# Deeper buffering of the value tiles with their row of ones in a pipelined attention and sign-weight FFN kernel

A Trainium2 kernel in raw Bass, reviewed for correctness before it was run.

## The reference

~~~python
import numpy as np
import jax
import jax.numpy as jnp
def _softmax(x, axis=-1):
    return jax.nn.softmax(x, axis=axis)
def _gelu(x):
    return jax.nn.gelu(x, approximate=True)
def _silu(x):
    return jax.nn.silu(x)
def _sigmoid(x):
    return jax.nn.sigmoid(x)
def _layernorm(x, axis=-1, eps=1e-05):
    m = jnp.mean(x, axis=axis, keepdims=True)
    v = jnp.var(x, axis=axis, keepdims=True)
    return (x - m) / jnp.sqrt(v + eps)
def _scatter_add(tgt, idx, src, axis=0):
    return tgt.at[idx].add(src)
def _segment_sum(src, seg, n):
    return jax.ops.segment_sum(src, seg, n)
kernel_name = 'mk_adaln_ffn_d1_seqx_r8_7691d2'
def setup_inputs(seed: int=0):
    np.random.seed(seed)
    _w = jnp.asarray
    def _rec_inputs():
        import jax
        import jax.numpy as jnp
        _rk = jax.random.key(seed)
        x = 7.22e-05 + 1 * jax.random.normal(jax.random.fold_in(_rk, 1), (16, 128, 256), jnp.float32)
        _lenS = 128 - jax.random.randint(jax.random.fold_in(_rk, 7), (16,), 0, max(1, 128 // 4) + 1, jnp.int32)
        _lenS2 = 128 - jax.random.randint(jax.random.fold_in(_rk, 8), (16,), 0, max(1, 128 // 4) + 1, jnp.int32)
        cond_2048 = jax.random.bernoulli(jax.random.fold_in(_rk, 11), 0.5063, (16, 256)).astype(jnp.float32)
        return (x, cond_2048)
    x, cond_2048 = _rec_inputs()
    def _L0_cond_setup():
        import jax, jax.numpy as jnp
        import numpy as np
        NH = 8
        NEG = -1e+30
        key = jax.random.key(seed)
        k1, k2, k3, k4 = jax.random.split(key, 4)
        B, D, T = (4, 128, 256)
        x = jax.random.normal(k1, (B, D, T), dtype=jnp.float32)
        mask = jax.random.randint(k2, (B, T), 0, 2).astype(jnp.float32)
        lim = float(np.sqrt(6.0 / (D + D)))
        Wq = jax.random.uniform(k3, (D, D), dtype=jnp.float32, minval=-lim, maxval=lim)
        Wo = jax.random.uniform(k4, (D, D), dtype=jnp.float32, minval=-lim, maxval=lim)
        return {'x': x, 'mask': mask, 'Wq': Wq, 'Wo': Wo}
    _L0_cond_all = _L0_cond_setup()
    _L0_cond_in = {k: v for k, v in _L0_cond_all.items() if k in ('Wq', 'Wo')}
    del _L0_cond_all
    def _L0_ffn_setup():
        import jax, jax.numpy as jnp
        import numpy as np
        @jax.custom_vjp
        def ste_sign(x):
            return jnp.sign(x)
        def _ste_fwd(x):
            return (jnp.sign(x), None)
        def _ste_bwd(_, g):
            return (g,)
        ste_sign.defvjp(_ste_fwd, _ste_bwd)
        D_MODEL = 256
        D_HIDDEN = 1024
        key = jax.random.key(seed)
        k_x, k_up, k_dn = jax.random.split(key, 3)
        x = jax.random.normal(k_x, (2, 256, D_MODEL), dtype=jnp.float32)
        up_weight = jax.random.normal(k_up, (D_HIDDEN, D_MODEL), dtype=jnp.float32) * 0.02
        down_weight = jax.random.normal(k_dn, (D_MODEL, D_HIDDEN), dtype=jnp.float32) * 0.02
        up_scale = jnp.ones((D_HIDDEN,), dtype=jnp.float32)
        down_scale = jnp.ones((D_MODEL,), dtype=jnp.float32)
        output_scale = jnp.ones((1,), dtype=jnp.float32)
        return {'x': x, 'up_weight': up_weight, 'down_weight': down_weight, 'up_scale': up_scale, 'down_scale': down_scale, 'output_scale': output_scale}
    _L0_ffn_all = _L0_ffn_setup()
    _L0_ffn_in = {k: v for k, v in _L0_ffn_all.items() if k in ('up_weight', 'down_weight', 'up_scale', 'down_scale', 'output_scale')}
    del _L0_ffn_all
    return {'x': x, 'cond_2048': cond_2048, 'L0_cond_Wq': _L0_cond_in['Wq'], 'L0_cond_Wo': _L0_cond_in['Wo'], 'L0_ffn_up_weight': _L0_ffn_in['up_weight'], 'L0_ffn_down_weight': _L0_ffn_in['down_weight'], 'L0_ffn_up_scale': _L0_ffn_in['up_scale'], 'L0_ffn_down_scale': _L0_ffn_in['down_scale'], 'L0_ffn_output_scale': _L0_ffn_in['output_scale']}
def reference(x, cond_2048, L0_cond_Wq, L0_cond_Wo, L0_ffn_up_weight, L0_ffn_down_weight, L0_ffn_up_scale, L0_ffn_down_scale, L0_ffn_output_scale):
    import jax
    import jax.numpy as jnp
    def _L0_cond_ref(x, mask, Wq, Wo):
        import jax, jax.numpy as jnp
        import numpy as np
        NH = 8
        NEG = -1e+30
        B, D, T = x.shape
        dk = D // NH
        scale = 1.0 / jnp.sqrt(jnp.asarray(dk, x.dtype))
        xt = jnp.transpose(x, (0, 2, 1))
        q = xt @ Wq.T
        qh = q.reshape(B, T, NH, dk).transpose(0, 2, 1, 3)
        scores = scale * jnp.einsum('bhqd,bhkd->bhqk', qh, qh)
        cmask = mask[:, None, None, :]
        rmask = mask[:, None, :, None]
        logits = (scores * cmask + (1.0 - cmask) * NEG) * rmask
        attn = jax.nn.softmax(logits, axis=-1)
        ctx = jnp.einsum('bhqk,bhkd->bhqd', attn, qh)
        ctx = ctx.transpose(0, 2, 1, 3).reshape(B, T, D)
        out = ctx @ Wo.T
        return jnp.transpose(out, (0, 2, 1))
    def _L0_ffn_ref(x, up_weight, down_weight, up_scale, down_scale, output_scale):
        import jax, jax.numpy as jnp
        import numpy as np
        @jax.custom_vjp
        def ste_sign(x):
            return jnp.sign(x)
        def _ste_fwd(x):
            return (jnp.sign(x), None)
        def _ste_bwd(_, g):
            return (g,)
        ste_sign.defvjp(_ste_fwd, _ste_bwd)
        D_MODEL = 256
        D_HIDDEN = 1024
        up_w = ste_sign(up_weight)
        down_w = ste_sign(down_weight)
        hidden = jnp.einsum('bsd,hd->bsh', x, up_w) * up_scale
        hidden = jax.nn.relu(hidden)
        out = jnp.einsum('bsh,dh->bsd', hidden, down_w) * down_scale
        return out * output_scale
    x = x + _L0_ffn_ref(_L0_cond_ref(x, cond_2048, L0_cond_Wq, L0_cond_Wo), L0_ffn_up_weight, L0_ffn_down_weight, L0_ffn_up_scale, L0_ffn_down_scale, L0_ffn_output_scale)
    return x
_drawn_inputs = setup_inputs
def setup_inputs(seed=0):
    import zlib
    import numpy as np
    out = dict(_drawn_inputs(seed))
    spreads = {'L0_ffn_up_scale': (1.0, 0.2), 'L0_ffn_down_scale': (1.0, 0.2)}
    factors = {}
    for name, (base, spread) in spreads.items():
        noise = np.random.default_rng([zlib.crc32(name.encode()), seed]).standard_normal(out[name].shape)
        drawn = base * np.exp(spread * noise) if base else spread * noise
        out[name] = jnp.asarray(drawn.astype(out[name].dtype))
    for name, factor in factors.items():
        out[name] = (out[name] * factor).astype(out[name].dtype)
    return out
~~~

## The kernel before

This version gave wrong values:

~~~text
output 0 (16, 128, 256): relative error 9.437e-01 (under 2e-2 is asked for); farthest at (3, 94, 228): -313.2288513183594 for 749.9029541015625
~~~

~~~python
from contextlib import ExitStack
import concourse.bass as bass
from concourse import mybir
F32 = mybir.dt.float32
F32R = mybir.dt.float32r
BF16 = mybir.dt.bfloat16
ACT = mybir.ActivationFunctionType
ALU = mybir.AluOpType
AX_X = mybir.AxisListType.X
B, D, T = 16, 128, 256
NH = 8
DK = D // NH
HID = 1024
P = 128
TT = T // P
HT = HID // P
HALF = NH // 2
SCALE = DK ** -0.5
NEG = -1e30 / SCALE
BLOCKS = 2 * T // 32
RING = 4
ROW_MID, ROW_HI, ROW_R, ROW_LO, ROW_NEG = 0, DK, 2 * DK, 2 * DK + 1, 3 * DK + 1
ROWS = 3 * DK + 2
K_MASKED = 6 * DK + 1
K_ALL = K_MASKED + 2
class Slot:
    def __init__(self, turn, j):
        self.turn, self.j = turn, j
        self.b = turn * RING + (2 + j)
        self.odd = j % 2 == 1
        self.pair = turn * 2 + j // 2
        self.pair_buf = (j // 2) % 2
    def batch(self, d):
        n = 2 + self.j + d
        return self.turn * RING + n, n % RING, self.turn + n // RING
def attention_ffn(nc, x, mask, wq_by_head, wq_by_dim, wo_t, up_t, down_t, up_scale, down_scale,
                  output_scale, out):
    parts = nc.dram_tensor("parts_dram", (B, ROWS, NH * T), BF16, kind="Internal").ap()
    ctx = ExitStack()
    with ctx:
        def sb(name, shape, dt=F32):
            return ctx.enter_context(nc.sbuf_tensor(name, shape, dt))
        def pb(name):
            return ctx.enter_context(nc.psum_tensor(name, [P, 512], F32))
        def sem(name):
            return ctx.enter_context(nc.semaphore(name))
        x_all = sb("x_all", [P, B, T])
        mask_all = sb("mask_all", [P, B, T])
        out_all = sb("out_all", [P, B, T])
        wq_h = sb("wq_h", [P, D])
        wq_d = sb("wq_d", [P, D])
        wo_pad = sb("wo_pad", [P, 2, D])
        up_raw = sb("up_raw", [P, TT, HID])
        down_raw = sb("down_raw", [P, HT, T])
        up_sign = sb("up_sign", [P, TT, HID], F32R)
        down_sign = sb("down_sign", [P, HT, T], F32R)
        up_sc = sb("up_sc", [P, HT])
        down_sc = sb("down_sc", [P, T])
        out_sc = sb("out_sc", [P, 1])
        out_scale = sb("out_scale", [P, T])
        ident = sb("ident", [P, P], BF16)
        mask16 = sb("mask16", [B, T])
        r16 = sb("r16", [B, T], BF16)
        neg16 = sb("neg16", [B, T], BF16)
        x_masked = [sb(f"x_masked{i}", [P, T]) for i in range(2)]
        x_copy = [sb(f"x_copy{i}", [P, T]) for i in range(2)]
        q_parts = [sb(f"q_parts{i}", [P, 3, T], BF16) for i in range(2)]
        q_rest = sb("q_rest", [P, T])
        key_stack = [sb(f"key_stack{i}", [P, NH, T], BF16) for i in range(RING)]
        query_stack = [sb(f"query_stack{i}", [P, NH, T], BF16) for i in range(RING)]
        v_ones = [sb(f"v_ones{i}", [P, TT, NH, 32]) for i in range(2)]
        maxima = sb("maxima", [P, 2, HALF, TT])
        neg_max = sb("neg_max", [P, 2, 2, HALF * TT], BF16)
        neg_max_rows = [sb(f"neg_max_rows{i}", [2 * HALF * TT, P], BF16) for i in range(2)]
        probs = sb("probs", [P, NH, TT * T])
        turned_context = sb("turned_context", [P, 2 * T])
        inverse_sums = sb("inverse_sums", [P, BLOCKS])
        normal_context = sb("normal_context", [P, 2 * T])
        context = sb("context", [P, 2, T])
        o_hi = [sb(f"o_hi{i}", [P, TT, 2, D], F32R) for i in range(2)]
        o_lo = [sb(f"o_lo{i}", [P, TT, 2, D], F32R) for i in range(2)]
        hidden = sb("hidden", [P, HT, 2 * D])
        hid_hi = sb("hid_hi", [P, HT, 2 * D], F32R)
        hid_lo = sb("hid_lo", [P, HT, 2 * D], F32R)
        ps_exp = [pb(f"ps_exp{i}") for i in range(2)]
        ps_max = [pb(f"ps_max{i}") for i in range(2)]
        ps_ctx = pb("ps_ctx")
        ps_proj = pb("ps_proj")
        ps_up = pb("ps_up")
        ps_down = pb("ps_down")
        ps_neg_max = ps_proj[0:2 * HALF * TT, 0:P // 2].bitcast(BF16)
        weights_loaded, wo_loaded = sem("weights_loaded"), sem("wo_loaded")
        x_first, x_rest = sem("x_first"), sem("x_rest")
        mask_loaded, mask_stored = sem("mask_loaded"), sem("mask_stored")
        ffn_loaded, scales_loaded = sem("ffn_loaded"), sem("scales_loaded")
        parts_stored = sem("parts_stored")
        stack_loaded = [sem(f"stack_loaded{i}") for i in range(RING)]
        max_loaded = [sem(f"max_loaded{i}") for i in range(2)]
        out_stored = sem("out_stored")
        zeroed, constants_set = sem("zeroed"), sem("constants_set")
        ident_zeroed, ident_made = sem("ident_zeroed"), sem("ident_made")
        x_masked_ready, x_prepared = sem("x_masked_ready"), sem("x_prepared")
        hid_lo_done, out_ready = sem("hid_lo_done"), sem("out_ready")
        projected, max_scored, exp_scored = sem("projected"), sem("max_scored"), sem("exp_scored")
        max_turned, attended, out_projected = sem("max_turned"), sem("attended"), sem("out_projected")
        up_done, down_done = sem("up_done"), sem("down_done")
        signs_made = sem("signs_made")
        q_hi_done, v_done, max_copied = sem("q_hi_done"), sem("v_done"), sem("max_copied")
        exp_done, o_hi_done, relu_done = sem("exp_done"), sem("o_hi_done"), sem("relu_done")
        mask_rows_made = sem("mask_rows_made")
        scale_made = sem("scale_made")
        q_rest_done, q_mid_done, q_lo_done = sem("q_rest_done"), sem("q_mid_done"), sem("q_lo_done")
        maxed, max_hi_done, max_split = sem("maxed"), sem("max_hi_done"), sem("max_split")
        context_turned, inverted, normalised = sem("context_turned"), sem("inverted"), sem("normalised")
        context_done, o_lo_done = sem("context_done"), sem("o_lo_done")
        hid_hi_done, scaled = sem("hid_hi_done"), sem("scaled")
        block = ctx.enter_context(nc.Block())
        def pipeline(engine, first, slot, last):
            first()
            for j in (-2, -1):
                slot(Slot(0, j), attends_before=j == -1, ffn=False, ahead1=True, ahead2=True)
            with engine.Fori(0, (B - RING) // RING) as turn:
                for j in range(RING):
                    slot(Slot(turn, j), attends_before=True, ffn=True, ahead1=True, ahead2=True)
            for j in (0, 1):
                slot(Slot((B - RING) // RING, j), attends_before=True, ffn=True, ahead1=j == 0, ahead2=False)
            last()
        @block.sync
        def _(sp):
            def load_parts(b, r):
                def rows(at, n, twice=False):
                    src = parts[b, at:at + n, :]
                    if twice:
                        src = bass.AP(src.tensor, src.offset, [[0, 2], [NH * T, n], [1, NH * T]])
                    return src
                key, query, done = key_stack[r], query_stack[r], stack_loaded[r]
                sp.dma_start(key[0:2 * DK, :, :], rows(ROW_MID, DK, True)).then_inc(done, 16)
                sp.dma_start(query[0:4 * DK, :, :], rows(ROW_MID, 2 * DK, True)).then_inc(done, 16)
                sp.dma_start(key[2 * DK:4 * DK, :, :], rows(ROW_HI, DK, True)).then_inc(done, 16)
                sp.dma_start(key[4 * DK:5 * DK, :, :], rows(ROW_HI, DK)).then_inc(done, 16)
                sp.dma_start(query[4 * DK:5 * DK, :, :], rows(ROW_LO, DK)).then_inc(done, 16)
                sp.dma_start(key[5 * DK:K_MASKED, :, :], rows(ROW_LO, DK + 1)).then_inc(done, 16)
                sp.dma_start(query[5 * DK:K_MASKED, :, :], rows(ROW_HI, DK + 1)).then_inc(done, 16)
            def store_parts(b, i):
                dst = parts[b, 0:2 * DK, :].rearrange("(s d) (h t) -> (d h) s t", s=2, h=NH)
                sp.wait_ge(q_hi_done, b + 1)
                sp.wait_ge(q_mid_done, b + 1)
                sp.dma_start(dst, q_parts[i][:, 0:2, :]).then_inc(parts_stored, 16)
                dst = parts[b, ROW_LO:ROW_LO + DK, :].rearrange("d (h t) -> (d h) t", h=NH)
                sp.wait_ge(q_lo_done, b + 1)
                sp.dma_start(dst, q_parts[i][:, 2, :]).then_inc(parts_stored, 16)
            def load_maxima(b, r, half):
                sp.wait_ge(max_copied, b * 2 + (half + 1))
                sp.dma_start(query_stack[r][K_MASKED:K_ALL, half * HALF:(half + 1) * HALF, :],
                             neg_max_rows[half][:, :]).then_inc(max_loaded[half], 16)
            def first():
                sp.dma_start(x_all[:, 0:2, :], x[0:2].rearrange("b p t -> p b t")).then_inc(x_first, 16)
                sp.dma_start(mask_all[:, 0:2, :], mask[0:2, :].partition_broadcast(P)).then_inc(x_first, 16)
                sp.dma_start(mask16[:, :], mask).then_inc(mask_loaded, 16)
                sp.dma_start(wq_h[:, :], wq_by_head).then_inc(weights_loaded, 16)
                sp.dma_start(wq_d[:, :], wq_by_dim).then_inc(weights_loaded, 16)
                sp.wait_ge(mask_rows_made, 1)
                for row, rows in ((ROW_R, r16), (ROW_NEG, neg16)):
                    for h in range(NH):
                        sp.dma_start(parts[:, row, h * T:(h + 1) * T], rows[:, :]).then_inc(mask_stored, 16)
                sp.wait_ge(mask_stored, 2 * NH * 16)
                for b in range(2):
                    store_parts(b, b)
                    sp.wait_ge(parts_stored, 32 * (b + 1))
                    if b == 0:
                        sp.wait_ge(constants_set, 1)
                    load_parts(b, b)
                sp.dma_start(x_all[:, 2:B, :], x[2:B].rearrange("b p t -> p b t")).then_inc(x_rest, 16)
                sp.dma_start(mask_all[:, 2:B, :], mask[2:B, :].partition_broadcast(P)).then_inc(x_rest, 16)
                load_maxima(0, 0, 0)
                sp.wait_ge(zeroed, 1)
                for j in range(HALF):
                    sp.dma_start(wo_pad[32 * j:32 * j + DK, :, :],
                                 wo_t.rearrange("(g j d) o -> j d g o", g=2, j=HALF)[j]).then_inc(wo_loaded, 16)
                sp.dma_start(up_raw[:, :, :], up_t.rearrange("(k p) n -> p k n", p=P)).then_inc(ffn_loaded, 16)
                sp.dma_start(down_raw[:, :, :], down_t.rearrange("(k p) n -> p k n", p=P)).then_inc(ffn_loaded, 16)
                sp.dma_start(up_sc[:, :], up_scale).then_inc(scales_loaded, 16)
                sp.dma_start(down_sc[:, :], down_scale.partition_broadcast(P)).then_inc(scales_loaded, 16)
                sp.dma_start(out_sc[:, :], output_scale.partition_broadcast(P)).then_inc(scales_loaded, 16)
            def store_out(pair):
                sp.wait_ge(out_ready, pair + 1)
                sp.dma_start(out[bass.ds(pair * 2, 2)].rearrange("b p t -> p b t"),
                             out_all[:, bass.ds(pair * 2, 2), :]).then_inc(out_stored, 16)
            def slot(s, attends_before, ffn, ahead1, ahead2):
                b, r, _ = s.batch(0)
                load_maxima(b, r, 1)
                if ahead2:
                    b2, r2, _ = s.batch(2)
                    store_parts(b2, r2 % 2)
                if ahead1:
                    b1, r1, _ = s.batch(1)
                    load_maxima(b1, r1, 0)
                if ahead2:
                    sp.wait_ge(parts_stored, b2 * 32 + 32)
                    load_parts(b2, r2)
                if ffn and s.odd:
                    store_out(s.pair)
            def last():
                store_out(B // 2 - 1)
                sp.wait_ge(out_stored, 16 * (B // 2))
            pipeline(sp, first, slot, last)
        @block.gpsimd
        def _(pool):
            def prepare(b, i):
                nc.gpsimd.tensor_tensor(x_masked[i][:, :], x_all[:, b, :], mask_all[:, b, :],
                                        ALU.mult).then_inc(x_masked_ready, 1)
                nc.gpsimd.tensor_copy(x_copy[i][:, :], x_all[:, b, :]).then_inc(x_prepared, 1)
            def first():
                pool.wait_ge(x_first, 32)
                for b in range(2):
                    prepare(b, b)
                nc.gpsimd.memset(ident[:, :], 0.0).then_inc(ident_zeroed, 1)
                pool.wait_ge(ident_zeroed, 1)
                nc.gpsimd.affine_select(out=ident[:, :], in_=ident[:, :], compare_op=ALU.not_equal, fill=1.0,
                                        base=0, pattern=[[-1, P]], channel_multiplier=1).then_inc(ident_made, 1)
                nc.gpsimd.memset(wo_pad[:, :, :], 0.0).then_inc(zeroed, 1)
                pool.wait_ge(x_rest, 32)
            def hid_low(pair, t):
                pool.wait_ge(hid_hi_done, pair * HT + (t + 1))
                nc.gpsimd.tensor_tensor(hid_lo[:, t, :], hidden[:, t, :], hid_hi[:, t, :],
                                        ALU.subtract).then_inc(hid_lo_done, 1)
            def residual(pair):
                pool.wait_ge(scaled, pair + 1)
                o = out_all[:, bass.ds(pair * 2, 2), :]
                nc.gpsimd.tensor_tensor(o, o, x_all[:, bass.ds(pair * 2, 2), :], ALU.add).then_inc(out_ready, 1)
            def slot(s, attends_before, ffn, ahead1, ahead2):
                if ahead2:
                    b2, r2, _ = s.batch(2)
                    pool.wait_ge(projected, b2 - 1)
                    prepare(b2, r2 % 2)
                if ffn:
                    for t in range(HALF):
                        hid_low(s.pair, t + (HALF if s.odd else 0))
                    if s.odd:
                        residual(s.pair)
            def last():
                for t in range(HT):
                    hid_low(B // 2 - 1, t)
                residual(B // 2 - 1)
            pipeline(pool, first, slot, last)
        @block.tensor
        def _(pe):
            def project(b, i, after_maxima):
                pe.wait_ge(x_masked_ready, b + 1)
                if after_maxima is not None:
                    pe.wait_ge(max_copied, after_maxima)
                nc.tensor.matmul(ps_proj[:, 0:T], wq_d[:, :], x_masked[i][:, :], start=True, stop=True)
                pe.wait_ge(x_prepared, b + 1)
                for t in range(TT):
                    mm = nc.tensor.matmul(ps_proj[:, T + t * D:T + (t + 1) * D], x_copy[i][:, t * P:(t + 1) * P],
                                          wq_h[:, :], start=True, stop=True)
                mm.then_inc(projected, 1)
            def score_max(b, r, uses, h):
                if h == 0:
                    pe.wait_ge(stack_loaded[r], uses * 112 + 112)
                if not (isinstance(b, int) and b == 0 and h < 2):
                    pe.wait_ge(maxed, b * NH + (h - 1))
                for t in range(TT):
                    mm = nc.tensor.matmul(ps_max[h % 2][:, t * T:(t + 1) * T],
                                          query_stack[r][0:K_MASKED, h, t * P:(t + 1) * P],
                                          key_stack[r][0:K_MASKED, h, :], start=True, stop=True)
                mm.then_inc(max_scored, 1)
            def score_exp(b, r, h):
                if h % HALF == 0:
                    pe.wait_ge(max_loaded[h // HALF], b * 16 + 16)
                if not (isinstance(b, int) and b == 0 and h < 2):
                    pe.wait_ge(exp_done, b * NH + (h - 1))
                for t in range(TT):
                    mm = nc.tensor.matmul(ps_exp[h % 2][:, t * T:(t + 1) * T],
                                          key_stack[r][0:K_ALL, h, t * P:(t + 1) * P],
                                          query_stack[r][0:K_ALL, h, :], start=True, stop=True)
                mm.then_inc(exp_scored, 1)
            def turn_maxima(b, half):
                pe.wait_ge(max_split, b * 2 + (half + 1))
                if half == 1:
                    pe.wait_ge(max_copied, b * 2 + 1)
                nc.tensor.transpose(ps_neg_max, neg_max[:, half, :, :].rearrange("p s c -> p (s c)"),
                                    ident[:, :]).then_inc(max_turned, 1)
            def attend(b, i, half):
                pe.wait_ge(exp_done, b * NH + (half + 1) * HALF)
                if half == 0:
                    pe.wait_ge(v_done, b + 1)
                for t in range(TT):
                    for j in range(HALF):
                        h = half * HALF + j
                        mm = nc.tensor.matmul(ps_ctx[32 * j:32 * j + 32, half * T:(half + 1) * T],
                                              v_ones[i][:, t, h, :], probs[:, h, t * T:(t + 1) * T],
                                              start=t == 0, stop=t == TT - 1)
                mm.then_inc(attended, 1)
            def project_out(b):
                pe.wait_ge(context_done, b + 1)
                for t in range(TT):
                    for g in range(2):
                        mm = nc.tensor.matmul(ps_ctx[:, t * D:(t + 1) * D], context[:, g, t * P:(t + 1) * P],
                                              wo_pad[:, g, :], start=g == 0, stop=g == 1)
                mm.then_inc(out_projected, 1)
            def up(pair, i, t):
                if t == 0:
                    pe.wait_ge(o_lo_done, pair * 2 + 2)
                else:
                    pe.wait_ge(relu_done, pair * HT + t)
                for n, (k, part) in enumerate((k, part) for k in range(TT) for part in (o_hi, o_lo)):
                    mm = nc.tensor.matmul(ps_up[:, 0:2 * D], up_sign[:, k, t * P:(t + 1) * P],
                                          part[i][:, k, :, :].rearrange("p b s -> p (b s)"),
                                          start=n == 0, stop=n == 2 * TT - 1)
                mm.then_inc(up_done, 1)
            def down(pair, bi, t):
                if bi == 0:
                    pe.wait_ge(hid_lo_done, pair * HT + (t + 1))
                for part in (hid_hi, hid_lo):
                    mm = nc.tensor.matmul(ps_down[:, bi * T:(bi + 1) * T], part[:, t, bi * D:(bi + 1) * D],
                                          down_sign[:, t, :], start=t == 0 and part is hid_hi,
                                          stop=t == HT - 1 and part is hid_lo)
                if bi == 1 and t == HT - 1:
                    mm.then_inc(down_done, 1)
            def first():
                pe.wait_ge(weights_loaded, 32)
                project(0, 0, None)
                pe.wait_ge(q_rest_done, 1)
                project(1, 1, None)
                pe.wait_ge(ident_made, 1)
                for h in range(NH):
                    score_max(0, 0, 0, h)
                    if h == 5:
                        pe.wait_ge(q_rest_done, 2)
                        turn_maxima(0, 0)
                pe.wait_ge(wo_loaded, 16 * HALF)
                pe.wait_ge(signs_made, 2)
            def slot(s, attends_before, ffn, ahead1, ahead2):
                b, r, uses = s.batch(0)
                for h in range(NH):
                    if h == 0:
                        turn_maxima(b, 1)
                    score_exp(b, r, h)
                    if ahead1:
                        b1, r1, uses1 = s.batch(1)
                        score_max(b1, r1, uses1, h)
                    if h == 0 and attends_before:
                        attend(b - 1, (r - 1) % 2, 1)
                    if h == 1 and ahead2:
                        b2, r2, _ = s.batch(2)
                        project(b2, r2 % 2, b * 2 + 2)
                    if h == 2 and attends_before:
                        project_out(b - 1)
                    if h == 5:
                        if attends_before:
                            pe.wait_ge(o_lo_done, b)
                        attend(b, r % 2, 0)
                    if h == 6 and ahead1:
                        if ahead2:
                            pe.wait_ge(q_rest_done, b2 + 1)
                        turn_maxima(b1, 0)
                    if ffn and not s.odd and h >= 4:
                        up(s.pair, s.pair_buf, h - 4)
                    if ffn and s.odd and h < 4:
                        up(s.pair, s.pair_buf, h + 4)
                    if ffn and s.odd and h >= 4:
                        for t in range(4):
                            down(s.pair, (h - 4) // 2, (h % 2) * 4 + t)
            def last():
                attend(B - 1, (B - 1) % 2, 1)
                project_out(B - 1)
                for t in range(HT):
                    up(B // 2 - 1, 1, t)
                for bi in range(2):
                    for t in range(HT):
                        down(B // 2 - 1, bi, t)
            pipeline(pe, first, slot, last)
        @block.scalar
        def _(act):
            def split_projection(b, i):
                act.wait_ge(projected, b + 1)
                if not (isinstance(b, int) and b < 2):
                    act.wait_ge(parts_stored, (b - 1) * 32)
                nc.scalar.copy(q_parts[i][:, 1, :], ps_proj[:, 0:T]).then_inc(q_hi_done, 1)
                nc.scalar.copy(v_ones[i][:, :, :, 0:DK],
                               ps_proj[:, T:2 * T].rearrange("p (t h d) -> p t h d", t=TT, h=NH)).then_inc(v_done, 1)
            def copy_maxima(b, half):
                act.wait_ge(max_turned, b * 2 + (half + 1))
                nc.scalar.copy(neg_max_rows[half][:, :], ps_neg_max).then_inc(max_copied, 1)
            def exps(b, h):
                act.wait_ge(exp_scored, b * NH + (h + 1))
                if h % HALF == 0 and not (isinstance(b, int) and b == 0):
                    act.wait_ge(attended, b * 2 + (h // HALF - 1))
                nc.scalar.activation(probs[:, h, :], ps_exp[h % 2][:, :], ACT.Exp, scale=SCALE).then_inc(exp_done, 1)
            def o_high(b, pair_buf, bi):
                act.wait_ge(out_projected, b + 1)
                nc.scalar.copy(o_hi[pair_buf][:, :, bi, :],
                               ps_ctx[:, 0:T].rearrange("p (t d) -> p t d", t=TT)).then_inc(o_hi_done, 1)
            def relu(pair, t):
                act.wait_ge(up_done, pair * HT + (t + 1))
                nc.scalar.activation(hidden[:, t, :], ps_up[:, 0:2 * D], ACT.Relu,
                                     scale=up_sc[:, t:t + 1]).then_inc(relu_done, 1)
            def slot(s, attends_before, ffn, ahead1, ahead2):
                b, r, _ = s.batch(0)
                for h in range(NH):
                    if h == 0:
                        copy_maxima(b, 1)
                    exps(b, h)
                    if h == 2 and ahead2:
                        b2, r2, _ = s.batch(2)
                        split_projection(b2, r2 % 2)
                    if h == 3 and attends_before:
                        o_high(b - 1, ((r - 1) % RING) // 2, (r - 1) % 2)
                    if h == 6 and ahead1:
                        copy_maxima(s.batch(1)[0], 0)
                    if ffn and not s.odd and h >= 4:
                        relu(s.pair, h - 4)
                    if ffn and s.odd and h < 4:
                        relu(s.pair, h + 4)
            def last():
                o_high(B - 1, 1, 1)
                for t in range(HT):
                    relu(B // 2 - 1, t)
            def first():
                for b in range(2):
                    split_projection(b, b)
                copy_maxima(0, 0)
                act.wait_ge(ffn_loaded, 32)
                nc.scalar.sign(up_sign[:, :, :], up_raw[:, :, :]).then_inc(signs_made, 1)
                nc.scalar.sign(down_sign[:, :, :], down_raw[:, :, :]).then_inc(signs_made, 1)
                act.wait_ge(scales_loaded, 48)
            pipeline(act, first, slot, last)
        @block.vector
        def _(dve):
            def split_projection(b, i):
                if not (isinstance(b, int) and b == 0):
                    dve.wait_ge(q_lo_done, b)
                dve.wait_ge(v_done, b + 1)
                dve.wait_ge(q_hi_done, b + 1)
                nc.vector.tensor_tensor(q_rest[:, :], ps_proj[:, 0:T], q_parts[i][:, 1, :],
                                        ALU.subtract).then_inc(q_rest_done, 1)
                dve.wait_ge(q_rest_done, b + 1)
                nc.vector.tensor_copy(q_parts[i][:, 0, :], q_rest[:, :]).then_inc(q_mid_done, 1)
                dve.wait_ge(q_mid_done, b + 1)
                nc.vector.tensor_tensor(q_parts[i][:, 2, :], q_rest[:, :], q_parts[i][:, 0, :],
                                        ALU.subtract).then_inc(q_lo_done, 1)
            def maximum(b, h):
                dve.wait_ge(max_scored, b * NH + (h + 1))
                nc.vector.reduce_max(maxima[:, h // HALF, h % HALF, :],
                                     ps_max[h % 2][:, :].rearrange("p (t k) -> p t k", t=TT),
                                     AX_X).then_inc(maxed, 1)
            def split_maxima(b, half):
                m = maxima[:, half, :, :].rearrange("p h t -> p (h t)")
                dve.wait_ge(maxed, b * NH + (half + 1) * HALF)
                nc.vector.tensor_scalar(neg_max[:, half, 0, :], m, -1.0, None, ALU.mult).then_inc(max_hi_done, 1)
                dve.wait_ge(max_hi_done, b * 2 + (half + 1))
                nc.vector.scalar_tensor_tensor(out=neg_max[:, half, 1, :], in0=m, scalar=-1.0,
                                               in1=neg_max[:, half, 0, :], op0=ALU.mult,
                                               op1=ALU.subtract).then_inc(max_split, 1)
            def normalise(b):
                turned = turned_context[:, :].rearrange("p (n c) -> p n c", c=32)
                dve.wait_ge(attended, b * 2 + 2)
                nc.vector.transpose(turned_context[:, :], ps_ctx[:, :]).then_inc(context_turned, 1)
                dve.wait_ge(context_turned, b + 1)
                nc.vector.reciprocal(inverse_sums[:, :], turned[:, :, DK]).then_inc(inverted, 1)
                dve.wait_ge(inverted, b + 1)
                if not (isinstance(b, int) and b == 0):
                    dve.wait_ge(context_done, b)
                nc.vector.tensor_tensor(normal_context[:, :].rearrange("p (n c) -> p n c", c=32)[:, :, 0:DK],
                                        turned[:, :, 0:DK],
                                        inverse_sums[:, :].rearrange("p (n a) -> p n a", a=1).broadcast_to(
                                            [P, BLOCKS, DK]), ALU.mult).then_inc(normalised, 1)
                dve.wait_ge(normalised, b + 1)
                nc.vector.transpose(context[:, :, :].rearrange("p g t -> p (g t)"),
                                    normal_context[:, :]).then_inc(context_done, 1)
            def o_low(b, pair_buf, bi):
                dve.wait_ge(o_hi_done, b + 1)
                nc.vector.tensor_tensor(o_lo[pair_buf][:, :, bi, :],
                                        ps_ctx[:, 0:T].rearrange("p (t d) -> p t d", t=TT),
                                        o_hi[pair_buf][:, :, bi, :], ALU.subtract).then_inc(o_lo_done, 1)
            def hid_high(pair, t):
                dve.wait_ge(relu_done, pair * HT + (t + 1))
                nc.vector.tensor_copy(hid_hi[:, t, :], hidden[:, t, :]).then_inc(hid_hi_done, 1)
            def scale_out(pair):
                dve.wait_ge(down_done, pair + 1)
                nc.vector.tensor_tensor(out_all[:, bass.ds(pair * 2, 2), :],
                                        ps_down[:, :].rearrange("p (b t) -> p b t", b=2),
                                        out_scale[:, :].rearrange("p (a t) -> p a t", a=1).broadcast_to([P, 2, T]),
                                        ALU.mult).then_inc(scaled, 1)
            def first():
                dve.wait_ge(mask_loaded, 16)
                nc.vector.tensor_copy(r16[:, :], mask16[:, :])
                nc.vector.tensor_scalar(neg16[:, :], mask16[:, :], -NEG, NEG, ALU.mult,
                                        ALU.add).then_inc(mask_rows_made, 1)
                for r in range(RING):
                    one = nc.vector.memset(key_stack[r][6 * DK:K_ALL, :, :], 1.0)
                for i in range(2):
                    one = nc.vector.memset(v_ones[i][:, :, :, DK:2 * DK], 1.0)
                nc.vector.memset(normal_context[:, :], 0.0)
                one.then_inc(constants_set, 1)
                for b in range(2):
                    split_projection(b, b)
                for h in range(NH):
                    maximum(0, h)
                    if h == HALF - 1:
                        split_maxima(0, 0)
                split_maxima(0, 1)
                dve.wait_ge(scales_loaded, 48)
                nc.vector.tensor_scalar(out_scale[:, :], down_sc[:, :], out_sc[:, 0:1], None,
                                        ALU.mult).then_inc(scale_made, 1)
                dve.wait_ge(scale_made, 1)
            def slot(s, attends_before, ffn, ahead1, ahead2):
                b, r, _ = s.batch(0)
                for h in range(NH):
                    if ahead1:
                        b1 = s.batch(1)[0]
                        maximum(b1, h)
                        if h == HALF - 1:
                            split_maxima(b1, 0)
                        if h == NH - 1:
                            split_maxima(b1, 1)
                    if h == 1 and attends_before:
                        normalise(b - 1)
                    if h == 2 and ahead2:
                        b2, r2, _ = s.batch(2)
                        split_projection(b2, r2 % 2)
                    if h == 3 and attends_before:
                        o_low(b - 1, ((r - 1) % RING) // 2, (r - 1) % 2)
                    if ffn and not s.odd and h >= 4:
                        hid_high(s.pair, h - 4)
                    if ffn and s.odd and h < 4:
                        hid_high(s.pair, h + 4)
                if ffn and s.odd:
                    scale_out(s.pair)
            def last():
                normalise(B - 1)
                o_low(B - 1, 1, 1)
                for t in range(HT):
                    hid_high(B // 2 - 1, t)
                scale_out(B // 2 - 1)
            pipeline(dve, first, slot, last)
def kernel(x, cond_2048, L0_cond_Wq, L0_cond_Wo, L0_ffn_up_weight, L0_ffn_down_weight, L0_ffn_up_scale,
           L0_ffn_down_scale, L0_ffn_output_scale):
    import numpy as np
    import concourse.bacc as bacc
    from concourse import mybir as mb
    from concourse.bass_utils import run_bass_kernel_spmd
    nc = bacc.Bacc("TRN2", target_bir_lowering=False, num_devices=1)
    wq_t = np.asarray(L0_cond_Wq).T
    laid = {
        "x": np.asarray(x),
        "mask": np.asarray(cond_2048),
        "wq_by_head": wq_t,
        "wq_by_dim": wq_t.reshape(D, NH, DK).transpose(0, 2, 1).reshape(D, D),
        "wo_t": np.asarray(L0_cond_Wo).T,
        "up_t": np.asarray(L0_ffn_up_weight).T,
        "down_t": np.asarray(L0_ffn_down_weight).T,
        "up_scale": np.asarray(L0_ffn_up_scale).reshape(HT, P).T,
        "down_scale": np.asarray(L0_ffn_down_scale),
        "output_scale": np.asarray(L0_ffn_output_scale),
    }
    laid = {f"in_{k}": np.ascontiguousarray(v) for k, v in laid.items()}
    args = [nc.dram_tensor(k, v.shape, mb.dt.from_np(v.dtype), kind="ExternalInput").ap() for k, v in laid.items()]
    out = nc.dram_tensor("out", (B, D, T), F32, kind="ExternalOutput").ap()
    attention_ffn(nc, *args, out)
    r = run_bass_kernel_spmd(nc, [laid], core_ids=[0])
    return r.results[0]["out"]
~~~

## The change

The projection of batch b+2 runs during the slot of batch b, so its value tile needs a home that batches b and b+1 are not still using. The change gives `v_ones` one buffer per ring position (four instead of two), indexes it by ring slot in the ScalarE copy and in both attention halves, and fills the ones columns of all four buffers. The two-deep `q_parts` and `x_copy` buffers keep their own parity index. No semaphore or wait changes.

~~~diff
--- before.py
+++ after.py
@@ -67,9 +67,9 @@
         q_parts = [sb(f"q_parts{i}", [P, 3, T], BF16) for i in range(2)]
         q_rest = sb("q_rest", [P, T])
         key_stack = [sb(f"key_stack{i}", [P, NH, T], BF16) for i in range(RING)]
         query_stack = [sb(f"query_stack{i}", [P, NH, T], BF16) for i in range(RING)]
-        v_ones = [sb(f"v_ones{i}", [P, TT, NH, 32]) for i in range(2)]
+        v_ones = [sb(f"v_ones{i}", [P, TT, NH, 32]) for i in range(RING)]
         maxima = sb("maxima", [P, 2, HALF, TT])
         neg_max = sb("neg_max", [P, 2, 2, HALF * TT], BF16)
         neg_max_rows = [sb(f"neg_max_rows{i}", [2 * HALF * TT, P], BF16) for i in range(2)]
         probs = sb("probs", [P, NH, TT * T])
@@ -280,17 +280,17 @@
                 if half == 1:
                     pe.wait_ge(max_copied, b * 2 + 1)
                 nc.tensor.transpose(ps_neg_max, neg_max[:, half, :, :].rearrange("p s c -> p (s c)"),
                                     ident[:, :]).then_inc(max_turned, 1)
-            def attend(b, i, half):
+            def attend(b, r, half):
                 pe.wait_ge(exp_done, b * NH + (half + 1) * HALF)
                 if half == 0:
                     pe.wait_ge(v_done, b + 1)
                 for t in range(TT):
                     for j in range(HALF):
                         h = half * HALF + j
                         mm = nc.tensor.matmul(ps_ctx[32 * j:32 * j + 32, half * T:(half + 1) * T],
-                                              v_ones[i][:, t, h, :], probs[:, h, t * T:(t + 1) * T],
+                                              v_ones[r][:, t, h, :], probs[:, h, t * T:(t + 1) * T],
                                               start=t == 0, stop=t == TT - 1)
                 mm.then_inc(attended, 1)
             def project_out(b):
                 pe.wait_ge(context_done, b + 1)
@@ -340,18 +340,18 @@
                     if ahead1:
                         b1, r1, uses1 = s.batch(1)
                         score_max(b1, r1, uses1, h)
                     if h == 0 and attends_before:
-                        attend(b - 1, (r - 1) % 2, 1)
+                        attend(b - 1, (r - 1) % RING, 1)
                     if h == 1 and ahead2:
                         b2, r2, _ = s.batch(2)
                         project(b2, r2 % 2, b * 2 + 2)
                     if h == 2 and attends_before:
                         project_out(b - 1)
                     if h == 5:
                         if attends_before:
                             pe.wait_ge(o_lo_done, b)
-                        attend(b, r % 2, 0)
+                        attend(b, r, 0)
                     if h == 6 and ahead1:
                         if ahead2:
                             pe.wait_ge(q_rest_done, b2 + 1)
                         turn_maxima(b1, 0)
@@ -362,9 +362,9 @@
                     if ffn and s.odd and h >= 4:
                         for t in range(4):
                             down(s.pair, (h - 4) // 2, (h % 2) * 4 + t)
             def last():
-                attend(B - 1, (B - 1) % 2, 1)
+                attend(B - 1, (B - 1) % RING, 1)
                 project_out(B - 1)
                 for t in range(HT):
                     up(B // 2 - 1, 1, t)
                 for bi in range(2):
@@ -372,14 +372,14 @@
                         down(B // 2 - 1, bi, t)
             pipeline(pe, first, slot, last)
         @block.scalar
         def _(act):
-            def split_projection(b, i):
+            def split_projection(b, i, r):
                 act.wait_ge(projected, b + 1)
                 if not (isinstance(b, int) and b < 2):
                     act.wait_ge(parts_stored, (b - 1) * 32)
                 nc.scalar.copy(q_parts[i][:, 1, :], ps_proj[:, 0:T]).then_inc(q_hi_done, 1)
-                nc.scalar.copy(v_ones[i][:, :, :, 0:DK],
+                nc.scalar.copy(v_ones[r][:, :, :, 0:DK],
                                ps_proj[:, T:2 * T].rearrange("p (t h d) -> p t h d", t=TT, h=NH)).then_inc(v_done, 1)
             def copy_maxima(b, half):
                 act.wait_ge(max_turned, b * 2 + (half + 1))
                 nc.scalar.copy(neg_max_rows[half][:, :], ps_neg_max).then_inc(max_copied, 1)
@@ -403,9 +403,9 @@
                         copy_maxima(b, 1)
                     exps(b, h)
                     if h == 2 and ahead2:
                         b2, r2, _ = s.batch(2)
-                        split_projection(b2, r2 % 2)
+                        split_projection(b2, r2 % 2, r2)
                     if h == 3 and attends_before:
                         o_high(b - 1, ((r - 1) % RING) // 2, (r - 1) % 2)
                     if h == 6 and ahead1:
                         copy_maxima(s.batch(1)[0], 0)
@@ -418,9 +418,9 @@
                 for t in range(HT):
                     relu(B // 2 - 1, t)
             def first():
                 for b in range(2):
-                    split_projection(b, b)
+                    split_projection(b, b, b)
                 copy_maxima(0, 0)
                 act.wait_ge(ffn_loaded, 32)
                 nc.scalar.sign(up_sign[:, :, :], up_raw[:, :, :]).then_inc(signs_made, 1)
                 nc.scalar.sign(down_sign[:, :, :], down_raw[:, :, :]).then_inc(signs_made, 1)
@@ -489,9 +489,9 @@
                 nc.vector.tensor_scalar(neg16[:, :], mask16[:, :], -NEG, NEG, ALU.mult,
                                         ALU.add).then_inc(mask_rows_made, 1)
                 for r in range(RING):
                     one = nc.vector.memset(key_stack[r][6 * DK:K_ALL, :, :], 1.0)
-                for i in range(2):
+                for i in range(RING):
                     one = nc.vector.memset(v_ones[i][:, :, :, DK:2 * DK], 1.0)
                 nc.vector.memset(normal_context[:, :], 0.0)
                 one.then_inc(constants_set, 1)
                 for b in range(2):
~~~

## The check

The check is the build for the chip, then a run in the instruction-level simulator with its race detector on. The run must end, and the outputs must be finite and agree with the reference within bounds. The ways it can end:

A. it passes
B. a data race: two accesses to the same memory (SBUF, PSUM or DRAM) that nothing orders, a PSUM bank conflict among them
C. a semaphore race: a wait that different increments can meet, or an increment or clear that is not ordered with a wait and can change what the wait sees
D. deadlock or hang: instructions wait on each other for ever, whether the build finds the cycle, the simulator stops, or the run times out
E. NaN or inf turns up in an output or on the way
F. wrong values: finite, but they differ from the reference by more than the check allows
G. a read of memory that was never written or still holds another tile's data, or an access out of bounds
H. the build refuses the kernel: no space, an operand or instruction that the hardware rules do not allow, or a check of the builder such as low-precision accumulation
I. the chip stops the program with an error

## The review, before the run

**Why the old version was wrong.** In slot b at h == 2, ScalarE runs `split_projection(b2, …)` for batch b+2. With two buffers it wrote `v_ones[b % 2]`. PE reads that buffer for batch b later, at h == 5 (`attend(b, …, 0)`) and at h == 0 of slot b+1. The waits ordered these accesses, so no race appeared, but batches 0–13 multiplied their probabilities by a later batch's values. That accounts for a large finite error.

**New `v_ones`, write after read.** In slot b the write goes to index (b+2) % 4, last used by batch b-2. Its final reader is `attend(b-2, …, 1)` at h == 0 of slot b-1. ScalarE waits `act.wait_ge(projected, b + 1)` with b2, and PE issues that projection at h == 1 of slot b, after the reader. Safe.

**Read after write.** `pe.wait_ge(v_done, b + 1)` counts one increment per batch in batch order. Half 1 comes later on the same engine. Safe.

**Indices.** Slots give r = b % 4: j = -2, -1 give 0, 1; j = 0..3 give 2, 3, 0, 1; the tail gives 2, 3. `(r - 1) % RING` maps r = 0 to 3. `last()` uses 15 % 4 = 3. `first()` passes `split_projection(b, b, b)`. All writers and readers agree.

**Ones columns.** The memset loop now covers `range(RING)`, and `constants_set` sits on the last of these memsets. SP waits for it before `load_parts(0, 0)`, and `stack_loaded` carries the order to PE before any `attend`. The ScalarE copy writes columns 0:16 and the memset 16:32, so the bytes are disjoint.

**Space.** `v_ones` costs 2048 B per partition per buffer, so the change adds 4096 B. All SBUF tensors sum to about 193.5 kB per partition, under the roughly 208 KiB usable according to the Trainium skill's SBUF page. PSUM stays at eight banks.

**Other buffers with the same look-ahead.**
- `q_parts`: ScalarE waits `parts_stored >= (b-1)*32`, and VectorE follows `q_hi_done`. Safe.
- `x_masked`, `x_copy`: Pool waits `projected >= b2 - 1`. Safe.
- `key_stack`, `query_stack`: rewritten for b+2 only after `max_copied >= 2b+2`, which follows PE's last use of batch b-2. Safe.
- `neg_max_rows`: rewritten after exps that depend on `max_loaded`. Safe.
- `probs`: `attended >= 2b-1` at h == 0 and `>= 2b` at h == 4 free each half. Safe.
- `o_hi`, `o_lo`: two pair buffers, rewritten after the `up` reads in PE order. Safe.

**PSUM.** `ps_proj` is shared with the transposed maxima. Projection waits for both copies (`max_copied >= 2b+2`), and the next transpose waits for `q_rest_done`, which follows `v_done`. `ps_ctx` half 0 waits `o_lo_done >= b`, and `project_out` waits `context_done`. The four head outputs lie in separate quadrants, so their interleaved start flags do not clear each other. `ps_down` finishes the bi = 0 group before bi = 1 starts.

**Layout and numerics.** With DK = 16 the stacked rows form mid·mid, mid·hi, hi·mid, hi·hi, hi·lo, lo·hi and neg·r: 97 rows, plus two rows for the negated maximum. A masked query has zero q and r = 0, so its attention is uniform, as in the reference. A masked key receives -4e30, which becomes -1e30 after `scale=SCALE`. The sums come from column DK after the 32×32 transpose, and `wo_pad` has zero rows where `normal_context` is zero. FFN tiles, scales and the high/low splits match the reference's axes.

**Counts and deadlock.** `stack_loaded` gets 7 × 16 = 112 per use against `uses * 112 + 112`. No wait or increment moved, and the previous version ran to the end.

**Least trust.** `bass.AP(src.tensor, src.offset, …)` in `load_parts` must keep the loop-dependent offset for batches 4 to 15. The old value error could have hidden a second fault there. Nothing in the code shows the offset being lost.

Chances: A 88%, B 3%, C 1%, D 1%, E 1%, F 4%, G 1%, H 1%, I 0%.

Forecast: A

## The result

The version passed the check.

## Why

Two runs decide the main point. The version with two `v_ones` buffers ended with relative error 9.437e-01, and this version passes. The diff touches only the depth and indices of `v_ones` and the memset of its ones columns.

**Why two buffers gave finite wrong values.** Slot b handles batch b. At h == 2, ScalarE copied batch b+2's values into `v_ones[b % 2]`, the buffer that still held batch b. At h == 5, PE ran `attend(b, r % 2, 0)`. That function first waits `exp_done` up to `b * NH + (half + 1) * HALF`, which includes `exps(b, 3)`, and ScalarE issues `exps(b, 3)` after that copy. The overwrite therefore always came first: it was ordered, it was wrong, and it was not a race. Counting slots with `ahead2=True` gives batches 0 to 13. The reported farthest point lies in batch 3, which fits, but no run lists the error per batch.

**Why four buffers hold.** The write in slot b goes to index (b+2) % 4, last used by batch b-2. That batch's final reader is `attend(b - 1, (r - 1) % RING, 1)` as issued in slot b-1. Two chains put the write after it:
- PE issues `project(b2, ...)` at h == 1 of slot b, and ScalarE waits `act.wait_ge(projected, b + 1)` for that batch.
- `exps(b, 0)` has already waited `attended` up to 2b-1, and the reader in question is increment 2b-2.

By this count, three buffers would also be ordered: batch b-1's last read is at h == 0 of slot b, before that projection. Not run. The loop body unrolls `RING` = 4 slots, so four buffers keep the Python index fixed on every trip.

**Slips that would have broken it.** None was run.
- Leaving the memset loop at `range(2)` would leave columns 16 to 31 of buffers 2 and 3 unwritten, and the simulator fills such memory with NaN.
- Keeping `% 2` in either `attend` call of the slot while the copy used `r2` would make batches 2 and 3, and later batches at those ring indices, multiply half of their heads by the wrong batch's values.
- Changing `q_parts[i]` to the ring index as well would go out of range, since that list still has two entries. This is why `split_projection` now takes both `i` and `r`.

**Ones columns.** `one.then_inc(constants_set, 1)` sits on the last `v_ones` memset. SP waits for it before `load_parts(0, 0)`, and PE waits for `stack_loaded` before its first scores, hence before any `attend`.

**Space.** Four buffers of 2048 B bring the tensors to 193,508 B per partition, and the build accepted it.

**The doubted offset.** `bass.AP(src.tensor, src.offset, ...)` fetches part of the stack rows for batches 4 to 15 inside the loop. Agreement over all outputs shows that it follows the loop variable.

The evidence does not settle how much margin the pass has, because no error figure is printed. It also does not isolate the wait lines one by one, since none was removed in a run.

## On a chip

No chip run is shown. The margin on silicon is open, although the bound of 2e-2 is wide. The PSUM page says a collision is a matter of bank and quadrant in time; the waits in the code order the shared banks `ps_proj` and `ps_ctx`, and the race detector, which counts PSUM bank conflicts, reported none in this run. No chip run confirms it.

## The review in hindsight

The forecast was right. The deciding step was to place the new write against the last reader of the same ring index: "PE issues that projection at h == 1 of slot b, after the reader." Together with the check that every writer and reader uses b % 4, this closed the indexing part of the change; the ones columns and the space were checked on their own. The review also traced in the code the old fault that the paragraph under The change implies: a look-ahead of two batches into two buffers.

One step is thin. "The waits ordered these accesses, so no race appeared" names no wait. The line that matters is the `exp_done` wait in `attend`, which covers `exps(b, 3)`, issued after the ScalarE copy. It also explains why the old version failed by value and not by a race.

The place it trusted least, the hand-built `bass.AP` in `load_parts`, proved sound.

## What to carry to other kernels

When a stage writes k batches ahead, count the batches whose data is still to be read at the moment of the write, and give the buffer at least one place more. A buffer that is too shallow can be fully ordered by semaphores and still be wrong, as in the first run here, so the absence of a race says nothing about whose data is read. When a buffer is deepened, follow every index, every constant fill and every sibling buffer that keeps its old depth, and find the wait that covers reuse, adding one where there is none.
